# A change to a kernel

A Trainium2 kernel in raw Bass. Each change is traced through the code before it is run; then its result is given, and at the end why.

## The inputs

From the reference program:

~~~python
kernel_name = 'mk_seq_preln_d2_jaxref_r4_8fb818'
~~~

The reference program's inputs, by name, type and shape:

~~~text
L0_attn_hidden_states: float32 [8, 512, 256]
L0_attn_W_q: float32 [256, 256]
L0_attn_W_k: float32 [256, 256]
L0_attn_W_v: float32 [256, 256]
L0_attn_W_b: float32 [256, 4]
L0_attn_conv_w_q: float32 [256, 4]
L0_attn_conv_w_k: float32 [256, 4]
L0_attn_conv_w_v: float32 [256, 4]
L0_attn_fir_short_w: float32 [4, 64, 3]
L0_attn_fir_long_w: float32 [4, 64, 31]
L0_attn_W_fuse1: float32 [1024, 512]
L0_attn_b_fuse1: float32 [512]
L0_attn_W_fuse2: float32 [512, 16]
L0_attn_b_fuse2: float32 [16]
L0_attn_others_log_tau: float32 [4]
L0_attn_norm_w: float32 [64]
L0_attn_W_o: float32 [256, 256]
L0_ffn_gate_w: float32 [8, 256]
L0_ffn_w1: float32 [8, 256, 1024]
L0_ffn_w2: float32 [8, 1024, 256]
L1_attn_W_qkv: float32 [256, 768]
L1_attn_qn_w: float32 [256]
L1_attn_kn_w: float32 [256]
L1_attn_W_out: float32 [256, 256]
L1_attn_b_out: float32 [256]
L1_ffn_w_gate: int32 [768, 256]
L1_ffn_w_up: int32 [768, 256]
L1_ffn_w_down: int32 [256, 768]
~~~

## The kernel

This version passes the check below. Parts that the changes do not touch are left out, as marked.

~~~python
import concourse.bass as bass
from concourse import mybir
from contextlib import ExitStack
F32 = mybir.dt.float32
I32 = mybir.dt.int32
U32 = mybir.dt.uint32
ALU = mybir.AluOpType
ACT = mybir.ActivationFunctionType
AX = mybir.AxisListType
P = 128
B, L, D = 8, 512, 256
NT = L // P
DB = D // P
H, DK = 4, 64
# ... lines 15 to 19 left out
C_EYE = 0
C_CAUSAL = C_EYE + P
C_HEADS = C_CAUSAL + P
C_PAIR = C_HEADS + P + 8
C_ONE = C_PAIR + P
C_MHALF = C_ONE + P
C_ROW0 = C_MHALF + 32
C_END = C_ROW0 + B * E
# ... lines 28 to 40 left out
def spread(ap, axis, n):
    shape = list(ap.shape)
    shape.insert(axis, n)
    return ap.unsqueeze(axis).broadcast_to(shape)
class Maker:
# ... lines 46 to 52 left out
    def sb(self, name, shape, dt=F32):
        return self.ctx.enter_context(self.nc.sbuf_tensor(self.prefix + name, shape, dt))
    def sem(self, name):
# ... lines 56 to 68 stand in the diff
    nc.vector.scalar_tensor_tensor(var[:, 0, :], var[:, 1, :], 0.25, var[:, 2, :], ALU.mult, ALU.add).then_inc(done, 1)
def need(eng, sem, n):
    if n > 0:
        eng.wait_ge(sem, n)
# ... lines 73 to 79 stand in the diff
        mk = Maker(nc, ctx, "a0_")
# ... lines 81 to 87 stand in the diff
        w_route = sb("w_route", [P, DB, P])
# ... lines 89 to 92 left out
        w_f1 = sb("w_f1", [P, 8, 2 * D])
# ... lines 94 to 98 left out
        small_w = sb("small_w", [P, DB, H])
        small_f = sb("small_f", [P, 4, 16])
        xa, xr = sb("xa", [P, NT, D]), sb("xr", [P, NT, D])
        stats, g_stats = sb("stats", [P, NT, 6]), sb("g_stats", [P, NT, 6])
# ... lines 103 to 108 stand in the diff
        q_ch = [sb(f"q_ch{j}", [P, DB, L]) for j in range(2)]
# ... lines 110 to 113 left out
        ss = sb("ss", [P, NT * 8])
        rs = [sb(f"rs{j}", [P, NT, 8]) for j in range(2)]
        br, ns = sb("br", [P, NT, H]), sb("ns", [P, NT, H])
        k_tok = [sb(f"k_tok{j}", [P, NT, D]) for j in range(2)]
        v_tok = [sb(f"v_tok{j}", [P, NT, D]) for j in range(2)]
        vk = sb("vk", [P, NT, H, 2, DK])
        Y = sb("Y", [P, NT * H, P])
        loc = [sb(f"loc{j}", [P, NT, H, P]) for j in range(2)]
# ... lines 122 to 125 left out
        TT = sb("TT", [P, NT * H, P + 64])
        Ta = [TT[0:32, :, P + 32 * g:P + 32 * g + 32] for g in range(2)]
# ... lines 128 to 141 stand in the diff
        lg, ex, wt = sb("lg", [P, NT * H, 4]), sb("ex", [P, NT * H, 4]), sb("wt", [P, NT * H, 4])
        mx, sm, pv = sb("mx", [P, NT * H]), sb("sm", [P, NT * H]), sb("pv", [P, NT * H])
# ... lines 144 to 150 left out
        loaded, gate_w_in, prep, prepared, tau_exp, route_w = (
            sem(n) for n in ("loaded", "gate_w_in", "prep", "prepared", "tau_exp", "route_w"))
        xa_in, xr_in, x1_out, xn_out = sem("xa_in"), sem("xr_in"), sem("x1_out"), sem("xn_out")
        stat_done, mean_ready, rstd_ready, xn_ready = (sem(n) for n in ("stat_done", "mean_ready", "rstd_ready", "xn_ready"))
        xT_ps, xT_ready, z_ps, ez_ready, beta_ready = (sem(n) for n in ("xT_ps", "xT_ready", "z_ps", "ez_ready", "beta_ready"))
        proj_ps, tap3_done, tap_ready, conv_done, pool_conv, silu_done = (
            sem(n) for n in ("proj_ps", "tap3_done", "tap_ready", "conv_done", "pool_conv", "silu_done"))
        kq_ps, sq_ready, k_ready, ss_ready, rs_ready, ns_ready = (
# ... lines 159 to 162 left out
        ta_ps, ta_ready = sem("ta_ps"), sem("ta_ready")
# ... lines 164 to 172 stand in the diff
            sem(n) for n in ("f_ps", "mixa_ready", "mixb_ready", "mix_ready", "osq_ready"))
        so_ready, ro_ready, on_ready = sem("so_ready"), sem("ro_ready"), sem("on_ready")
        oT_ps, oT_ready, y_ps, x1_ready = sem("oT_ps"), sem("oT_ready"), sem("y_ps"), sem("x1_ready")
        g_stat, g_mean_ready, g_rstd_ready, g_xn_ready, rT_ps, rT_ready, sc_ps, sc_ready, g_ex_ready, g_den_ready, prob_done = (
            sem(n) for n in ("g_stat", "g_mean_ready", "g_rstd_ready", "g_xn_ready", "rT_ps", "rT_ready", "sc_ps", "sc_ready",
                             "g_ex_ready", "g_den_ready", "prob_done"))
        def bank(n, lo=0, hi=512):
            return ps[:, n, lo:hi]
        def by_head(ap):
            return ap.rearrange("p (h c) -> p h c", h=H)
# ... lines 183 to 201 left out
        def _(sp):
            with nc.allow_non_contiguous_dma(reason="small parameters"):
# ... lines 204 to 226 left out
                for it in range(B + 2):
# ... lines 228 to 250 left out
                    if b is not None:
                        sp.wait_ge(solved, (b + 1) * NSOLVE)
                        need(sp, TT_in, 64 * b)
                        for half in range(2):
# ... lines 255 to 261 stand in the diff
                sp.wait_ge(xn_out, 16 * B)
# ... lines 263 to 268 left out
        def _(dve):
            nc.vector.memset(w_beta[:].rearrange("p c n -> p (c n)"), 0.0).then_inc(prep, 1)
# ... lines 271 to 278 stand in the diff
                                    normw[:, 0:1], None, ALU.mult).then_inc(prepared, 1)
            dve.wait_ge(route_w, 1)
# ... lines 281 to 300 stand in the diff
                    if s > 1:
# ... lines 302 to 305 left out
            def fir(b, lo, hi):
# ... lines 307 to 364 left out
            def kq_sums(b, p):
                for t in (2 * p, 2 * p + 1):
                    dve.wait_ge(sq_ready, b * 4 + t + 1)
                    nc.vector.reduce_sum(ss[:, 8 * t:8 * t + 8], sq[t % 2][:].rearrange("p (h c) -> p h c", c=DK),
                                         axis=AX.X).then_inc(ss_ready, 1)
                dve.wait_ge(ss_ready, b * 6 + 3 * p + 2)
                nc.vector.tensor_scalar(ss[:, 16 * p:16 * p + 16], ss[:, 16 * p:16 * p + 16], 1e-6, None, ALU.add).then_inc(ss_ready, 1)
            def betas(b):
                dve.wait_ge(ez_ready, b + 1)
                e1 = ez[:].rearrange("p (t h) -> p t h", t=NT)
                nc.vector.tensor_scalar(beta[:], e1, 1.0, None, ALU.add).then_inc(beta_ready, 1)
                dve.wait_ge(beta_ready, 2 * b + 1)
# ... lines 377 to 383 stand in the diff
                dve.wait_ge(ns_ready, 2 * b + 1)
                need(dve, Y_ready, b * 4)
                nc.vector.scalar_tensor_tensor(ns[:], br[:], -1.0, rk, ALU.mult, ALU.mult).then_inc(ns_ready, 1)
            def masked_loc(b, p):
                dve.wait_ge(gl_ps, b * 4 + 2 * p + 2)
                for a in range(2):
                    nc.vector.tensor_tensor(loc[b % 2][:, 2 * p:2 * p + 2, a:H:2, :],
                                            bank(4 + a).rearrange("p (t k c) -> p t k c", t=2, k=2),
                                            spread(causal, 1, 2), ALU.mult).then_inc(loc_ready, 1)
# ... lines 393 to 398 left out
            def o_norm(e, p):
                dve.wait_ge(ro_ready, e * 2 + p + 1)
                for t in (2 * p, 2 * p + 1):
                    nc.vector.tensor_tensor(by_head(o[:, t, :]), by_head(o[:, t, :]),
                                            spread(ro[:, H * t:H * t + H], 2, DK), ALU.mult).then_inc(on_ready, 1)
            def add_out(e, p):
                if p == 0:
                    dve.wait_ge(xr_in, 16 * (e + 1))
                for t in (2 * p, 2 * p + 1):
                    dve.wait_ge(y_ps, e * 4 + t + 1)
                    nc.vector.tensor_tensor(xr[:, t, :], bank(t % 2, D, 2 * D), xr[:, t, :], ALU.add).then_inc(x1_ready, 1)
            def route_stats(e):
                dve.wait_ge(x1_ready, e * NT + NT)
# ... lines 412 to 426 stand in the diff
                dve.wait_ge(sc_ready, e * 3 + 1)
                nc.vector.reduce_max(g_top[:], sc[:], axis=AX.X).then_inc(sc_ready, 1)
                dve.wait_ge(sc_ready, e * 3 + 2)
                nc.vector.tensor_tensor(sc[:], sc[:], spread(g_top[:], 2, E), ALU.subtract).then_inc(sc_ready, 1)
            def route_prob(r):
                dve.wait_ge(g_ex_ready, r + 1)
                nc.vector.reduce_sum(g_den[:], g_ex[:], axis=AX.X).then_inc(g_den_ready, 1)
                dve.wait_ge(g_den_ready, r * 2 + 1)
# ... lines 435 to 451 stand in the diff
                for half in range(2):
                    nc.vector.memset(spare[64 * half:64 * half + 64, half:512:34], 1.0).then_inc(solved, 1)
# ... lines 454 to 461 left out
            def join(b, d, e, r):
                k = [FIR_EARLY]
                def rest_of(n):
                    if d is not None:
                        fir(d, k[0], k[0] + n)
                        k[0] += n
# ... lines 468 to 490 left out
                rest_of(4)
                if e is not None:
                    mix_sum(e, 2)
# ... lines 494 to 557 stand in the diff
            def conv(b, m):
# ... lines 559 to 564 left out
            def mixb_of(e, t):
# ... lines 566 to 571 left out
                ins.then_inc(mixb_ready, 1)
                pool.wait_ge(mixb_ready, e * 8 + 2 * t + 1)
                pool.tensor_tensor(mixb[t % 2][:, 0, :], mixb[t % 2][:, 0, :], mixb[t % 2][:, 1, :], ALU.add).then_inc(mixb_ready, 1)
# ... lines 575 to 590 stand in the diff
                need(pool, t_out, b * 32)
# ... lines 592 to 596 left out
                for k in range(31):
# ... lines 598 to 604 left out
                    pool.tensor_tensor(m, spread(Yp[:, k + 1:32, k], 1, c), spread(Tp[:, 0:c, k], 2, r), ALU.mult).then_inc(solved, 1)
# ... lines 606 to 612 stand in the diff
                for t in range(NT):
                    pool.tensor_tensor(vk[:, t, :, 1, :], by_head(k_tok[b % 2][:, t, :]), spread(ns[:, t, :], 2, DK), ALU.mult).then_inc(vk_ready, 1)
                    pool.tensor_tensor(vk[:, t, :, 0, :], by_head(v_tok[b % 2][:, t, :]), spread(br[:, t, :], 2, DK), ALU.mult).then_inc(vk_ready, 1)
            def join(b, d, e, r):
# ... lines 617 to 625 left out
                    mixb_of(e, 3)
# ... lines 627 to 634 stand in the diff
                if b:
                    solve(b, e)
                elif b == 0:
                    norm_pow(1)
                if b is not None:
                    vk_of(b)
                elif e is not None:
                    route_pow(e)
# ... lines 643 to 645 left out
        def _(act):
            act.wait_ge(loaded, 16 * NLOAD)
            nc.scalar.activation(rtau[:], rtau[:], ACT.Exp).then_inc(tau_exp, 1)
            def tap3(b, m):
                act.wait_ge(proj_ps, b * 6 + PROJ.index(m) + 1)
                nc.scalar.activation(ch(b, m), bank(PROJ_BANK[m]), ACT.Copy, scale=conv_w[:, m, 3:4]).then_inc(tap3_done, 1)
                if m in on_pool:
                    need(act, pool_conv, b * 6 + 3 * on_pool[m])
                    for k in range(1, 4):
                        nc.scalar.activation(tap[:, k - 1, 0:L - k], bank(PROJ_BANK[m], 0, L - k), ACT.Copy,
                                             scale=conv_w[:, m, 3 - k:4 - k]).then_inc(tap_ready, 1)
# ... lines 657 to 682 left out
            def t32_out(d):
                for g in range(2):
                    act.wait_ge(t32_ps, 2 * d + g + 1)
                    q = slice(64 * g, 64 * g + 32)
                    nc.scalar.activation(TT[q, :, 64 * g + 32:64 * g + 64], ps[q, 6 + g, :].rearrange("p (n c) -> p n c", c=32),
                                         ACT.Copy).then_inc(t32_ready, 1)
            def half_out(d, src_ps, dst, done):
                for g in range(2):
# ... lines 691 to 706 stand in the diff
                    nc.scalar.activation(osq[:, t, :], o[:, t, :], ACT.Square).then_inc(osq_ready, 1)
            def oT_out(e, t):
                act.wait_ge(oT_ps, e * 4 + t + 1)
                nc.scalar.activation(oT[t % 2][:].rearrange("p a c -> p (a c)"), bank(t % 2, 0, D), ACT.Copy).then_inc(oT_ready, 1)
            def join(b, d, e, r):
# ... lines 712 to 767 left out
                if b is not None:
# ... lines 769 to 776 stand in the diff
                if b is not None:
                    scaled_Y(b, 2)
                    scaled_Y(b, 3)
                if d is not None:
                    wT_out(d, 0)
                    wT_out(d, 1)
# ... lines 783 to 810 stand in the diff
            mm = nc.tensor.matmul
# ... lines 812 to 831 left out
            def project(b, m, e):
                if m in (4, 5) and e is not None:
                    pe.wait_ge(mixa_ready, e * 4 + 2 + m - 4 + 1)
                for c in range(DB):
                    ins = mm(bank(PROJ_BANK[m]), w_qkv[:, c, m * P:(m + 1) * P], xT[b % 2][:, c, :], start=c == 0, stop=c == DB - 1)
                ins.then_inc(proj_ps, 1)
            def f_of(e, t):
# ... lines 839 to 845 stand in the diff
                                                  firT[e % 2][:, kind, c, t * P:(t + 1) * P], eye)
# ... lines 847 to 895 left out
            def gram(b, p, bk):
# ... lines 897 to 904 left out
                for t in (2 * p, 2 * p + 1):
                    for hb in range(DB):
                        for a in range(2):
                            r = slice(64 * a, 64 * a + 64)
                            at = (t % 2) * 2 * P + hb * P
# ... lines 910 to 929 stand in the diff
                if t >= 2:
                    pe.wait_ge(x1_ready, e * 4 + t - 1)
                elif b is not None:
# ... lines 933 to 936 left out
            def out_mm(e, t):
                pe.wait_ge(oT_ready, e * 4 + t + 1)
                for c in range(DB):
                    ins = mm(bank(t % 2, D, 2 * D), oT[t % 2][:, c, :], w_o[:, c, :], start=c == 0, stop=c == 1)
                ins.then_inc(y_ps, 1)
            def hidden(d, m, lo, hi):
# ... lines 943 to 975 stand in the diff
                pe.wait_ge(d_ready, d * 4 + t + 1)
                if t:
                    pe.wait_ge(dT_ready, d * 4 + t)
                for c in range(DB):
                    ins = nc.tensor.transpose(bank(7, (t % 2) * D + c * P, (t % 2) * D + (c + 1) * P), d_tok[:, t, c * P:(c + 1) * P], eye)
                ins.then_inc(dT_ps, 1)
            def route_T(e, c):
                pe.wait_ge(g_xn_ready, e * 4 + 4)
                if c:
                    pe.wait_ge(rT_ready, e * 2 + c)
                for t in range(NT):
                    ins = nc.tensor.transpose(bank(7, t * P, (t + 1) * P), gxn[:, t, c * P:(c + 1) * P], eye)
                ins.then_inc(rT_ps, 1)
# ... lines 989 to 994 left out
            def join(b, d, e, r):
# ... lines 996 to 1043 left out
                if b is not None:
                    pe.wait_ge(silu_done, b * 6 + 6)
                    v_T(b, 0)
# ... lines 1047 to 1054 stand in the diff
                    out_T(e, 0, b)
                    out_T(e, 1, b)
                if d is not None:
                    w_T(d, 0)
                    w_T(d, 1)
                if e is not None:
                    out_mm(e, 0)
# ... lines 1062 to 1129 stand in the diff
                            if t == 0:
                                pe.wait_ge(hid_ready, d * 4 + c + 1)
                            ins = mm(bank(6, t * P, (t + 1) * P), hidT[:, c, t * P:(t + 1) * P], w_f2[:, c, :], start=c == 0, stop=c == 3)
# ... lines 1133 to 1138 left out
        sb, sem = mk.sb, mk.sem
# ... lines 1140 to 1224 left out
        eye = const[:, C_EYE:C_EYE + P]
# ... lines 1226 to 1238 left out
        sb, sem = mk.sb, mk.sem
        mhalf = const[:, C_MHALF:C_MHALF + NT]
# ... lines 1241 to 1244 left out
        stats = sb("stats", [P, NT, 6])
        mean, var, rstd = sb("mean", [P, NT]), sb("var", [P, 3, NT]), sb("rstd", [P, NT])
        xn, f_in = sb("xn", [P, NT, D]), sb("f_in", [P, NT, D])
# ... lines 1248 to 1267 left out
        stat_done, mean_ready, rstd_ready, xn_ready, xT_ps, xT_ready = (
            sem(n) for n in ("stat_done", "mean_ready", "rstd_ready", "xn_ready", "xT_ps", "xT_ready"))
# ... lines 1270 to 1276 left out
        g_ps, g_ready, u_ps, h_ready, y_ps, y_ready = (
            sem(n) for n in ("g_ps", "g_ready", "u_ps", "h_ready", "y_ps", "y_ready"))
        stored = [sem(f"stored{j}") for j in range(3)]
        mm = nc.tensor.matmul
        block = ctx.enter_context(nc.Block())
        def bank(n, lo=0, hi=512):
            return ps[:, n, lo:hi]
# ... lines 1284 to 1331 left out
            def hidden(f, m):
                dve.wait_ge(u_ps, f * HB + m + 1)
                dve.wait_ge(g_ready, f * HB + m + 1)
                if m == 0:
                    dve.wait_ge(y_ps, f * NT)
                nc.vector.tensor_tensor(hT[:, m, :], bank(6 + m % 2), gs[:, m % 2, :], ALU.mult).then_inc(h_ready, 1)
# ... lines 1338 to 1384 left out
            def norm_rows(n):
                dve.wait_ge(mean_ready, (n + 1) * MERGE)
                dve.wait_ge(rstd_ready, n + 1)
                dve.wait_ge(xT_ps, n * 2)
                for t in range(NT):
                    nc.vector.tensor_scalar(xn[:, t, :], xw[n % 3][:, t, :], mean[:, t:t + 1], rstd[:, t:t + 1],
                                            ALU.subtract, ALU.mult).then_inc(xn_ready, 1)
# ... lines 1392 to 1698 left out
            def out_mm(n, t):
                pe.wait_ge(oT_ready, n * NT + t + 1)
                for c in range(DB):
                    ins = mm(bank(t % 2, D, 2 * D), oT[t % 2][:, c, :], wout[:, c, :], start=c == 0, stop=c == DB - 1)
                ins.then_inc(wo_ps, 1)
# ... lines 1704 to 1824 left out
        const = mk.sb("const", [P, C_END])
        ps = ctx.enter_context(nc.psum_tensor("ps", [P, 8, 512], F32))
# ... lines 1827 to 1861 left out
~~~

## The check

Each version is built for the chip and then run in the instruction-level simulator with its race detector on. The run must end, and the outputs must be finite and agree with the reference within bounds. A version can fail by a data race, a semaphore race, a deadlock, NaN or inf, wrong values, a read of memory that it has not written, or a refusal by the build. The simulator fills memory that was never written with NaN and refuses most reads of bytes that still belong to an earlier tile.

## Change 1, to the kernel above

~~~diff
--- before.py
+++ after.py
@@ -56,13 +56,13 @@
         self.sems.append(self.nc.alloc_semaphore(self.prefix + name))
         return self.sems[-1]
 MERGE = 7
-def merge_stats(nc, dve, stats, mean, var, done, i):
+def merge_stats(nc, dve, stats, mean, var, done, i, half=0.5):
     ev, od = stats[:, :, 1], stats[:, :, 4]
     nc.vector.tensor_tensor(mean[:], ev, od, ALU.add).then_inc(done, 1)
     nc.vector.tensor_tensor(var[:, 1, :], ev, od, ALU.subtract).then_inc(done, 1)
     nc.vector.tensor_tensor(var[:, 2, :], stats[:, :, 2], stats[:, :, 5], ALU.add).then_inc(done, 1)
     dve.wait_ge(done, i * MERGE + 3)
-    nc.vector.tensor_scalar(mean[:], mean[:], 0.5, None, ALU.mult).then_inc(done, 1)
+    nc.vector.tensor_scalar(mean[:], mean[:], half, None, ALU.mult).then_inc(done, 1)
     nc.vector.tensor_scalar(var[:, 2, :], var[:, 2, :], 1.0 / D, 1e-5, ALU.mult, ALU.add).then_inc(done, 1)
     nc.vector.tensor_tensor(var[:, 1, :], var[:, 1, :], var[:, 1, :], ALU.mult).then_inc(done, 1)
     dve.wait_ge(done, i * MERGE + 6)
@@ -73,7 +73,8 @@
 PROJ = (2, 3, 0, 1, 4, 5)
 PROJ_BANK = (4, 5, 2, 3, 0, 1)
 NFIR = 2 * (TAPS_S + TAPS_L)
-FIR_EARLY = 20
+FIR_EARLY = 24
+FIR_JOIN = 15
 NSOLVE = 3 + 2 * 31
 def attention0(nc, A, const, x_in, ps, prob, xn_dram, acc_dram, y_dram, t_dram):
     with ExitStack() as ctx:
@@ -81,7 +82,6 @@
         sb, sem = mk.sb, mk.sem
         eye = const[:, C_EYE:C_EYE + P]
         causal = spread(const[:, C_CAUSAL:C_CAUSAL + P], 1, 2)
-        same_head = spread(const[:, C_PAIR:C_PAIR + P], 1, DB)
         mhalf = const[:, C_MHALF:C_MHALF + 32]
         w_qkv = sb("w_qkv", [P, DB, 3 * D])
         w_beta = sb("w_beta", [P, DB, P])
@@ -103,6 +103,7 @@
         mean, g_mean = sb("mean", [P, NT]), sb("g_mean", [P, NT])
         var, g_var = sb("var", [P, 3, NT]), sb("g_var", [P, 3, NT])
         rstd, g_rstd = sb("rstd", [P, NT]), sb("g_rstd", [P, NT])
+        off, g_off = sb("off", [P, NT]), sb("g_off", [P, NT])
         xn, gxn = sb("xn", [P, NT, D]), sb("gxn", [P, NT, D])
         xT = [sb(f"xT{j}", [P, DB, L]) for j in range(2)]
         k_ch = sb("k_ch", [P, DB, L])
@@ -128,14 +129,14 @@
         Z32 = [spare[0:32, 512 * g:512 * g + 512].rearrange("p (n c) -> p n c", c=32) for g in range(2)]
         Z64 = Yp[0:64].rearrange("p a b -> p (a b)").rearrange("p (n c) -> p n c", c=64)
         T11 = spare[0:64].rearrange("p (n c) -> p n c", c=64)
-        w_tok = [sb(f"w_tok{j}", [P, D]) for j in range(2)]
-        nwT = [sb(f"nwT{t}", [P, DB, P]) for t in range(NT)]
+        nwT = sb("nwT", [P, NT, DB, P])
         uadj = sb("uadj", [P, NT, D])
-        S = [sb("S", [P, DB, P]), w_tok[1][:].rearrange("p (a c) -> p a c", a=DB)]
+        S = sb("S", [P, 2, DB, P])
         d_tok = sb("d_tok", [P, NT, D])
         dT = sb("dT", [P, DB, L])
         firT = [sb(f"firT{j}", [P, 2, DB, L]) for j in range(2)]
         hidT = sb("hidT", [P, 4, L])
+        w_tok = hidT[:, 0:2, :].rearrange("p j (k d) -> p (j k) d", k=2)
         mixa = [hidT[:, j, :].rearrange("p (k d) -> p k d", k=2) for j in range(2)]
         mixb = [hidT[:, 2 + j, :].rearrange("p (k d) -> p k d", k=2) for j in range(2)]
         o = dT[:].rearrange("p c l -> p (c l)").rearrange("p (t d) -> p t d", t=NT)
@@ -164,9 +165,9 @@
         z32_ps, z32_ready, t32_ps, t32_ready = (sem(n) for n in ("z32_ps", "z32_ready", "t32_ps", "t32_ready"))
         t11_ps, t11_ready, z64_ps, z64_ready, t64_ps, t64_ready = (
             sem(n) for n in ("t11_ps", "t11_ready", "z64_ps", "z64_ready", "t64_ps", "t64_ready"))
-        uw_ps, w_ready, u_in, wT_ps, wT_ready = sem("uw_ps"), sem("w_ready"), sem("u_in"), sem("wT_ps"), sem("wT_ready")
-        ws_ps, u_ready, o_ps, d_ready, s_ps, s_ready, dT_ps, dT_ready = (
-            sem(n) for n in ("ws_ps", "u_ready", "o_ps", "d_ready", "s_ps", "s_ready", "dT_ps", "dT_ready"))
+        w_ps, w_ready, wT_ps, wT_ready = sem("w_ps"), sem("w_ready"), sem("wT_ps"), sem("wT_ready")
+        u_ps, u_ready, o_ps, d_ready, s_ps, s_ready, dT_ps, dT_ready = (
+            sem(n) for n in ("u_ps", "u_ready", "o_ps", "d_ready", "s_ps", "s_ready", "dT_ps", "dT_ready"))
         fir_step, hid_ps, hid_ready, lg_ps = sem("fir_step"), sem("hid_ps"), sem("hid_ready"), sem("lg_ps")
         ml_ready, ex_ready, wt_ready = sem("ml_ready"), sem("ex_ready"), sem("wt_ready")
         f_ps, mixa_ready, mixb_ready, mix_ready, osq_ready = (
@@ -255,7 +256,7 @@
                             sp.dma_start(t_dram[:, :, half:32:2, :].rearrange("q n c i -> (q n) c i"),
                                          Tp[64 * half:64 * half + 64]).then_inc(t_out, 16)
                         sp.wait_ge(t_out, 32 * (b + 1))
-                        need(sp, uw_ps, 4 * b)
+                        need(sp, u_ps, 4 * b)
                         for q in range(4):
                             sp.dma_start(TT[32 * q:32 * q + 32, :, 32 * q:32 * q + 32], t_dram[q].rearrange("n j i -> j n i")).then_inc(TT_in, 16)
                 sp.wait_ge(x1_out, 16 * B)
@@ -271,8 +272,9 @@
             nc.vector.memset(w_route[:].rearrange("p c n -> p (c n)"), 0.0).then_inc(prep, 1)
             nc.vector.memset(w_f2[:].rearrange("p c n -> p (c n)"), 0.0).then_inc(prep, 1)
             nc.vector.memset(TT[:].rearrange("p n c -> p (n c)"), 0.0).then_inc(prep, 1)
+            nc.vector.memset(S[:].rearrange("p j a c -> p (j a c)"), 0.0).then_inc(prep, 1)
             dve.wait_ge(loaded, 16 * NLOAD)
-            dve.wait_ge(prep, 4)
+            dve.wait_ge(prep, 5)
             nc.vector.tensor_copy(w_beta[:, :, 0:H], small_w[:]).then_inc(prepared, 1)
             nc.vector.tensor_copy(w_f2[:, :, 0:16], small_f[:]).then_inc(prepared, 1)
             nc.vector.tensor_scalar(w_o[:].rearrange("p c n -> p (c n)"), w_o[:].rearrange("p c n -> p (c n)"),
@@ -281,20 +283,13 @@
             nc.vector.tensor_copy(w_route[:, :, 0:E], bank(7, 0, DB * E).rearrange("p (c e) -> p c e", c=DB)).then_inc(prepared, 1)
             dve.wait_ge(tau_exp, 1)
             nc.vector.reciprocal(rtau[:], rtau[:]).then_inc(prep, 1)
-            dve.wait_ge(prep, 5)
+            dve.wait_ge(prep, 6)
             def norm_stats(b):
                 dve.wait_ge(xa_in, 16 * (b + 1))
                 for t in range(NT):
                     nc.vector.bn_stats(stats[:, t, :], xa[:, t, :]).then_inc(stat_done, 1)
                 dve.wait_ge(stat_done, b * NT + NT)
-                merge_stats(nc, dve, stats, mean, var, mean_ready, b)
-            def norm_rows(b):
-                dve.wait_ge(mean_ready, b * MERGE + MERGE)
-                dve.wait_ge(rstd_ready, b + 1)
-                need(dve, xT_ps, b * 2)
-                for t in range(NT):
-                    nc.vector.tensor_scalar(xn[:, t, :], xa[:, t, :], mean[:, t:t + 1], rstd[:, t:t + 1],
-                                            ALU.subtract, ALU.mult).then_inc(xn_ready, 1)
+                merge_stats(nc, dve, stats, mean, var, mean_ready, b, half=-0.5)
             def conv(b, m):
                 dve.wait_ge(tap3_done, b * 6 + PROJ.index(m) + 1)
                 for s in range(1, 4):
@@ -377,7 +372,7 @@
                 nc.vector.reciprocal(beta[:], beta[:]).then_inc(beta_ready, 1)
             def scales(b):
                 rk = rs[b % 2][:, :, 0:H]
-                dve.wait_ge(rs_ready, b * 2 + 2)
+                dve.wait_ge(rs_ready, b * 3 + 2)
                 dve.wait_ge(beta_ready, 2 * b + 2)
                 need(dve, vk_ready, b * 8)
                 nc.vector.tensor_tensor(br[:], beta[:], rk, ALU.mult).then_inc(ns_ready, 1)
@@ -412,15 +407,7 @@
                 for t in range(NT):
                     nc.vector.bn_stats(g_stats[:, t, :], xr[:, t, :]).then_inc(g_stat, 1)
                 dve.wait_ge(g_stat, e * NT + NT)
-                merge_stats(nc, dve, g_stats, g_mean, g_var, g_mean_ready, e)
-            def route_rows(e):
-                dve.wait_ge(g_mean_ready, e * MERGE + MERGE)
-                dve.wait_ge(g_rstd_ready, e + 1)
-                need(dve, xn_out, 16 * e)
-                need(dve, rT_ps, 2 * e)
-                for t in range(NT):
-                    nc.vector.tensor_scalar(gxn[:, t, :], xr[:, t, :], g_mean[:, t:t + 1], g_rstd[:, t:t + 1],
-                                            ALU.subtract, ALU.mult).then_inc(g_xn_ready, 1)
+                merge_stats(nc, dve, g_stats, g_mean, g_var, g_mean_ready, e, half=-0.5)
             def route_scores(e):
                 dve.wait_ge(sc_ps, e + 1)
                 nc.vector.tensor_copy(sc[:], bank(7).rearrange("p (t e) -> p t e", t=NT)[:, :, 0:E]).then_inc(sc_ready, 1)
@@ -435,17 +422,6 @@
                 nc.vector.reciprocal(g_den[:], g_den[:]).then_inc(g_den_ready, 1)
                 dve.wait_ge(g_den_ready, r * 2 + 2)
                 nc.vector.tensor_tensor(prob[:, :, r * E:(r + 1) * E], g_ex[:], spread(g_den[:], 2, E), ALU.mult).then_inc(prob_done, 1)
-            def scan_u(d, t):
-                dve.wait_ge(ws_ps, d * 3 + t)
-                dve.wait_ge(u_in, d * 4 + 4)
-                nc.vector.tensor_tensor(uadj[:, t, :], bank(0, 0, D), uadj[:, t, :], ALU.add).then_inc(u_ready, 1)
-            def scan(d, t):
-                if t < NT - 1:
-                    dve.wait_ge(s_ps, d * 3 + t + 1)
-                    nc.vector.tensor_tensor(S[t % 2][:], bank(6, 0, D).rearrange("p (a c) -> p a c", a=DB), same_head, ALU.mult).then_inc(s_ready, 1)
-                dve.wait_ge(o_ps, d * 4 + t + 1)
-                nc.vector.tensor_tensor(by_head(d_tok[:, t, :]), by_head(bank(1, 0, D)),
-                                        spread(rs[d % 2][:, t, H:2 * H], 2, DK), ALU.mult).then_inc(d_ready, 1)
             def solve_first():
                 nc.vector.memset(spare[:, 0:512], 0.0).then_inc(solved, 1)
                 dve.wait_ge(solved, 1)
@@ -494,64 +470,40 @@
                     mix_sum(e, 3)
                 if b is not None:
                     kq_sums(b, 0)
+                    kq_sums(b, 1)
                     conv(b, 5)
-                    kq_sums(b, 1)
                 if e is not None:
                     o_norm(e, 0)
+                if b is not None:
+                    scales(b)
+                if e is not None:
                     o_sums(e, 1)
+                rest_of(4)
+                if e is not None:
+                    o_norm(e, 1)
+                if b is not None:
+                    masked_loc(b, 0)
+                rest_of(4)
+                if e is not None:
+                    add_out(e, 0)
+                if b is not None:
+                    masked_loc(b, 1)
                 rest_of(3)
-                if b is not None:
-                    scales(b)
-                if e is not None:
-                    o_norm(e, 1)
-                if b is not None:
-                    masked_loc(b, 0)
-                rest_of(8)
-                if e is not None:
-                    add_out(e, 0)
-                rest_of(10)
                 if e is not None:
                     add_out(e, 1)
                     route_stats(e)
-                if b is not None:
-                    masked_loc(b, 1)
                 if b is not None and b + 1 < B:
                     norm_stats(b + 1)
             def main(b, d, e, nxt):
-                k = [0]
-                def more(n):
-                    if b is not None:
-                        fir(b, k[0], k[0] + n)
-                        k[0] += n
-                at = [FIR_EARLY + 25]
-                def last(n):
-                    fir(d, at[0], min(at[0] + n, NFIR))
-                    at[0] += n
-                if d is not None:
-                    scan(d, 0)
-                    last(5)
-                    scan_u(d, 1)
-                    last(5)
-                    scan(d, 1)
-                    last(5)
-                    scan_u(d, 2)
-                    last(3)
-                    scan(d, 2)
-                    last(5)
-                    scan_u(d, 3)
-                if e is not None:
-                    route_rows(e)
-                if nxt is not None:
-                    norm_rows(nxt)
-                if d is not None:
-                    scan(d, 3)
+                if d is not None:
+                    fir(d, FIR_EARLY + FIR_JOIN, NFIR)
                 if b == 0:
                     solve_first()
-                more(FIR_EARLY)
+                if b is not None:
+                    fir(b, 0, FIR_EARLY)
                 if e is not None:
                     route_scores(e)
             norm_stats(0)
-            norm_rows(0)
             stages(join, main)
         @block.gpsimd
         def _(pool):
@@ -575,16 +527,23 @@
             def norm_pow(b):
                 pool.wait_ge(mean_ready, b * MERGE + MERGE)
                 pool.tensor_tensor(rstd[:], var[:, 0, :], mhalf[:, 0:NT], ALU.pow).then_inc(rstd_ready, 1)
+                pool.wait_ge(rstd_ready, 2 * b + 1)
+                pool.tensor_tensor(off[:], mean[:], rstd[:], ALU.mult).then_inc(rstd_ready, 1)
             def o_pow(e, p):
                 pool.wait_ge(so_ready, e * 6 + 3 * p + 3)
                 pool.tensor_tensor(ro[:, 8 * p:8 * p + 8], so[:, 8 * p:8 * p + 8], mhalf[:, 0:8], ALU.pow).then_inc(ro_ready, 1)
-            def kq_pow(b, p):
+            def k_pow(b, p):
                 pool.wait_ge(ss_ready, b * 6 + 3 * p + 3)
-                pool.tensor_tensor(rs[b % 2][:, 2 * p:2 * p + 2, :], ss[:, 16 * p:16 * p + 16].rearrange("p (t h) -> p t h", t=2),
-                                   mhalf[:, 0:16].rearrange("p (t h) -> p t h", t=2), ALU.pow).then_inc(rs_ready, 1)
+                pool.tensor_tensor(rs[b % 2][:, 2 * p:2 * p + 2, 0:H], ss[:, 16 * p:16 * p + 16].rearrange("p (t h) -> p t h", t=2)[:, :, 0:H],
+                                   mhalf[:, 0:8].rearrange("p (t h) -> p t h", t=2), ALU.pow).then_inc(rs_ready, 1)
+            def q_pow(b):
+                pool.tensor_tensor(rs[b % 2][:, :, H:2 * H], ss[:].rearrange("p (t h) -> p t h", t=NT)[:, :, H:2 * H],
+                                   mhalf[:, 0:16].rearrange("p (t h) -> p t h", t=NT), ALU.pow).then_inc(rs_ready, 1)
             def route_pow(e):
                 pool.wait_ge(g_mean_ready, e * MERGE + MERGE)
                 pool.tensor_tensor(g_rstd[:], g_var[:, 0, :], mhalf[:, 0:NT], ALU.pow).then_inc(g_rstd_ready, 1)
+                pool.wait_ge(g_rstd_ready, 2 * e + 1)
+                pool.tensor_tensor(g_off[:], g_mean[:], g_rstd[:], ALU.mult).then_inc(g_rstd_ready, 1)
             def solve(b, e):
                 n = b * NSOLVE
                 need(pool, t64_ps, b * 2)
@@ -606,7 +565,7 @@
                     pool.wait_ge(solved, n + 4 + 2 * k)
                     pool.tensor_tensor(Tp[:, 0:c, k + 1:32], Tp[:, 0:c, k + 1:32], m, ALU.add).then_inc(solved, 1)
             def vk_of(b):
-                need(pool, uw_ps, b * 4)
+                need(pool, u_ps, b * 4)
                 pool.wait_ge(ns_ready, 2 * b + 2)
                 pool.wait_ge(k_ready, b * 4 + 4)
                 pool.wait_ge(v_ready, b * 2 + 2)
@@ -627,8 +586,9 @@
                 if b is not None:
                     conv(b, 4)
                 if b is not None:
-                    kq_pow(b, 0)
-                    kq_pow(b, 1)
+                    k_pow(b, 0)
+                    k_pow(b, 1)
+                    q_pow(b)
                 if e is not None:
                     o_pow(e, 1)
             def main(b, d, e, nxt):
@@ -691,16 +651,48 @@
                     act.wait_ge(src_ps, 2 * d + g + 1)
                     nc.scalar.activation(dst[:, 8 * g:8 * g + 8, :], ps[0:64, 6 + g, :].rearrange("p (n c) -> p n c", c=64),
                                          ACT.Copy).then_inc(done, 1)
-            def uw_out(d, t):
-                uw = by_head(bank(6 + t % 2))
-                act.wait_ge(uw_ps, d * 4 + t + 1)
-                if t >= 2:
-                    act.wait_ge(wT_ps, d * 4 + t - 1)
-                nc.scalar.activation(by_head(w_tok[t % 2][:]), uw[:, :, DK:2 * DK], ACT.Copy).then_inc(w_ready, 1)
-                nc.scalar.activation(by_head(uadj[:, t, :]), uw[:, :, 0:DK], ACT.Copy).then_inc(u_in, 1)
-            def wT_out(d, t):
-                act.wait_ge(wT_ps, d * 4 + t + 1)
-                nc.scalar.activation(nwT[t][:].rearrange("p a c -> p (a c)"), bank(6 + t % 2, 0, D), ACT.Copy).then_inc(wT_ready, 1)
+            def w_out(d, g, e):
+                act.wait_ge(w_ps, d * 2 + g + 1)
+                if e is not None:
+                    act.wait_ge(mix_ready, e * 8 + 8)
+                nc.scalar.activation(w_tok[:, 2 * g:2 * g + 2, :], bank(6 + g).rearrange("p (t c) -> p t c", t=2), ACT.Copy).then_inc(w_ready, 1)
+            def wT_out(d, g):
+                act.wait_ge(wT_ps, d * 2 + g + 1)
+                nc.scalar.activation(nwT[:, 2 * g:2 * g + 2, :, :].rearrange("p t a c -> p (t a c)"), bank(6 + g), ACT.Copy).then_inc(wT_ready, 1)
+            def u_out(d, t):
+                act.wait_ge(u_ps, d * 4 + t + 1)
+                nc.scalar.activation(uadj[:, t, :], bank(0 if t else 7, 0, D), ACT.Copy).then_inc(u_ready, 1)
+            def s_out(d, t):
+                act.wait_ge(s_ps, d * 3 + t + 1)
+                for a in range(2):
+                    q = slice(64 * a, 64 * a + 64)
+                    ins = nc.scalar.activation(S[q, t % 2, :, 64 * a:64 * a + 64], ps[q, 6, 0:D].rearrange("p (a c) -> p a c", a=DB)[:, :, 64 * a:64 * a + 64], ACT.Copy)
+                ins.then_inc(s_ready, 1)
+            def d_out(d, t, e):
+                act.wait_ge(o_ps, d * 4 + t + 1)
+                if t == 0:
+                    act.wait_ge(rs_ready, d * 3 + 3)
+                    if e is not None:
+                        act.wait_ge(mixb_ready, e * 8 + 8)
+                for h in range(H):
+                    at = h * DK
+                    ins = nc.scalar.activation(d_tok[:, t, at:at + DK], bank(1, at, at + DK), ACT.Copy, scale=rs[d % 2][:, t, H + h:H + h + 1])
+                ins.then_inc(d_ready, 1)
+            def dT_out(d, t):
+                act.wait_ge(dT_ps, d * 4 + t + 1)
+                nc.scalar.activation(dT[:, :, t * P:(t + 1) * P], bank(7, (t % 2) * D, (t % 2 + 1) * D).rearrange("p (a c) -> p a c", a=DB),
+                                     ACT.Copy).then_inc(dT_ready, 1)
+            def norm_rows(b):
+                act.wait_ge(rstd_ready, 2 * b + 2)
+                need(act, xT_ps, b * 2)
+                for t in range(NT):
+                    nc.scalar.activation(xn[:, t, :], xa[:, t, :], ACT.Identity, bias=off[:, t:t + 1], scale=rstd[:, t:t + 1]).then_inc(xn_ready, 1)
+            def route_rows(e):
+                act.wait_ge(g_rstd_ready, 2 * e + 2)
+                need(act, xn_out, 16 * e)
+                need(act, rT_ps, 2 * e)
+                for t in range(NT):
+                    nc.scalar.activation(gxn[:, t, :], xr[:, t, :], ACT.Identity, bias=g_off[:, t:t + 1], scale=g_rstd[:, t:t + 1]).then_inc(g_xn_ready, 1)
             def out_squares(e, p):
                 for t in (2 * p, 2 * p + 1):
                     act.wait_ge(mix_ready, e * 8 + 2 * t + 2)
@@ -769,8 +761,8 @@
                     scaled_Y(b, 0)
                     scaled_Y(b, 1)
                 if d is not None:
-                    uw_out(d, 0)
-                    uw_out(d, 1)
+                    w_out(d, 0, e)
+                    w_out(d, 1, e)
                 if e is not None:
                     oT_out(e, 0)
                     oT_out(e, 1)
@@ -783,28 +775,38 @@
                 if e is not None:
                     oT_out(e, 2)
                     oT_out(e, 3)
-                if d is not None:
-                    uw_out(d, 2)
-                    uw_out(d, 3)
-                    wT_out(d, 2)
-                    wT_out(d, 3)
             def main(b, d, e, nxt):
                 if d is not None:
-                    for t in range(NT):
-                        act.wait_ge(dT_ps, d * 4 + t + 1)
-                        nc.scalar.activation(dT[:, :, t * P:(t + 1) * P], bank(7, (t % 2) * D, (t % 2 + 1) * D).rearrange("p (a c) -> p a c", a=DB),
-                                             ACT.Copy).then_inc(dT_ready, 1)
-                    if e is not None:
-                        route_out(e)
+                    u_out(d, 0)
+                    s_out(d, 0)
+                    d_out(d, 0, e)
+                    u_out(d, 1)
+                    s_out(d, 1)
+                    d_out(d, 1, e)
+                    u_out(d, 2)
+                    dT_out(d, 0)
+                    s_out(d, 2)
+                    d_out(d, 2, e)
+                    u_out(d, 3)
+                    dT_out(d, 1)
+                    d_out(d, 3, e)
+                    dT_out(d, 2)
+                    dT_out(d, 3)
+                if e is not None:
+                    route_rows(e)
+                if nxt is not None:
+                    norm_rows(nxt)
+                if e is not None:
+                    route_out(e)
+                if d is not None:
                     for m in range(4):
                         act.wait_ge(hid_ps, d * 4 + m + 1)
                         nc.scalar.activation(hidT[:, m, :], bank(2 + m), ACT.Gelu, bias=b_f1[:, m:m + 1]).then_inc(hid_ready, 1)
-                elif e is not None:
-                    route_out(e)
             def route_out(e):
                 for c in range(DB):
                     act.wait_ge(rT_ps, e * 2 + c + 1)
                     nc.scalar.activation(rT[:, c, :], bank(7), ACT.Copy).then_inc(rT_ready, 1)
+            norm_rows(0)
             stages(join, main)
         @block.tensor
         def _(pe):
@@ -839,7 +841,7 @@
                 if t >= 2:
                     pe.wait_ge(mixa_ready, e * 4 + t - 1)
                 else:
-                    pe.wait_ge((u_ready, d_ready)[t], (e * 3 + 3, e * 4 + 4)[t])
+                    pe.wait_ge((u_ready, d_ready)[t], e * 4 + 4)
                 for kind in range(2):
                     for c in range(DB):
                         ins = nc.tensor.transpose(bank(t % 2, (2 * kind + c) * P, (2 * kind + c + 1) * P),
@@ -910,20 +912,21 @@
                             ins = mm(ps[:, bk + a, at:at + P], k_ch[r, hb, t * P:(t + 1) * P], other[r, hb, t * P:(t + 1) * P],
                                      start=True, stop=True)
                 ins.then_inc(gl_ps, 1)
-            def u_w(d, t):
-                if t == 0:
+            def w_of(d, g):
+                if g == 0:
                     pe.wait_ge(t64_ready, 2 * d + 2)
                     pe.wait_ge(vk_ready, d * 8 + 8)
-                if t >= 2:
-                    pe.wait_ge(wT_ready, d * 4 + t - 1)
-                for h in range(H):
-                    ins = mm(bank(6 + t % 2, h * P, (h + 1) * P), TT[:, t * H + h, 0:P], vk[:, t, h, :, :].rearrange("p k c -> p (k c)"), start=True, stop=True)
-                ins.then_inc(uw_ps, 1)
-            def w_T(d, t):
-                pe.wait_ge(w_ready, d * 4 + t + 1)
-                pe.wait_ge(u_in, d * 4 + t + 1)
-                for hb in range(DB):
-                    ins = nc.tensor.transpose(bank(6 + t % 2, hb * P, (hb + 1) * P), w_tok[t % 2][:, hb * P:(hb + 1) * P], eye)
+                for t in (2 * g, 2 * g + 1):
+                    for h in range(H):
+                        at = t % 2 * D + h * DK
+                        ins = mm(bank(6 + g, at, at + DK), TT[:, t * H + h, 0:P], vk[:, t, h, 1, :], start=True, stop=True)
+                ins.then_inc(w_ps, 1)
+            def w_T(d, g):
+                pe.wait_ge(w_ready, d * 2 + g + 1)
+                for t in (2 * g, 2 * g + 1):
+                    for hb in range(DB):
+                        at = t % 2 * D + hb * P
+                        ins = nc.tensor.transpose(bank(6 + g, at, at + P), w_tok[:, t, hb * P:(hb + 1) * P], eye)
                 ins.then_inc(wT_ps, 1)
             def out_T(e, t, b):
                 pe.wait_ge(on_ready, e * 4 + t + 1)
@@ -943,33 +946,41 @@
                 gate_in = [xT[d % 2][:, 0, :], xT[d % 2][:, 1, :], firT[d % 2][:, 0, 0, :], firT[d % 2][:, 0, 1, :],
                            firT[d % 2][:, 1, 0, :], firT[d % 2][:, 1, 1, :], dT[:, 0, :], dT[:, 1, :]]
                 for c in range(lo, hi):
-                    ins = mm(bank(2 + m), w_f1[:, c, m * P:(m + 1) * P], gate_in[c], start=c == 0, stop=c == 7)
+                    ins = mm(bank(2 + m), w_f1[:, c, m * P:(m + 1) * P], gate_in[c], start=c == 0, stop=c == 5)
                 return ins
-            def scan_ws(d, t):
+            def u_of(d, t, e):
+                if t == 1 and e is not None:
+                    pe.wait_ge(x1_ready, e * 4 + 4)
+                if t >= 2:
+                    pe.wait_ge(u_ready, d * 4 + t)
+                for h in range(H):
+                    at = h * DK
+                    ins = mm(bank(0 if t else 7, at, at + DK), TT[:, t * H + h, 0:P], vk[:, t, h, 0, :], start=h == 0, stop=t == 0, skip_group_check=True)
+                if t == 0:
+                    ins.then_inc(u_ps, 1)
+            def u_less(d, t):
                 pe.wait_ge(s_ready, d * 3 + t)
-                pe.wait_ge(wT_ready, d * 4 + 4)
-                if t >= 2:
-                    pe.wait_ge(u_ready, d * 3 + t - 1)
                 for hb in range(DB):
-                    ins = mm(bank(0, hb * P, (hb + 1) * P), nwT[t][:, hb, :], S[(t - 1) % 2][:, hb, :], start=True, stop=True)
-                ins.then_inc(ws_ps, 1)
-            def scan_out(d, t):
+                    at = hb * P
+                    ins = mm(bank(0, at, at + P), nwT[:, t, hb, :], S[:, (t - 1) % 2, hb, :], start=False, stop=True, skip_group_check=True)
+                ins.then_inc(u_ps, 1)
+            def scan_s(d, t):
+                pe.wait_ge(u_ready, d * 4 + t + 1)
+                for hb in range(DB):
+                    ins = mm(bank(6, hb * P, (hb + 1) * P), k_tok[d % 2][:, t, hb * P:(hb + 1) * P], uadj[:, t, hb * P:(hb + 1) * P],
+                             start=t == 0 and hb == 0, stop=t == NT - 2 and hb == DB - 1, skip_group_check=True)
+                ins.then_inc(s_ps, 1)
+            def scan_o(d, t):
+                pe.wait_ge(u_ready, d * 4 + t + 1)
                 if t:
                     pe.wait_ge(d_ready, d * 4 + t)
-                    pe.wait_ge(u_ready, d * 3 + t)
-                else:
-                    pe.wait_ge(u_in, d * 4 + 4)
-                if t < NT - 1:
-                    for hb in range(DB):
-                        ins = mm(bank(6, hb * P, (hb + 1) * P), k_tok[d % 2][:, t, hb * P:(hb + 1) * P], uadj[:, t, hb * P:(hb + 1) * P],
-                                 start=t == 0 and hb == 0, stop=t == NT - 2 and hb == DB - 1, skip_group_check=True)
-                    ins.then_inc(s_ps, 1)
                 for hb in range(DB):
+                    at = hb * P
                     if t:
-                        mm(bank(1, hb * P, (hb + 1) * P), q_ch[d % 2][:, hb, t * P:(t + 1) * P], S[(t - 1) % 2][:, hb, :], start=True, stop=False, skip_group_check=True)
+                        mm(bank(1, at, at + P), q_ch[d % 2][:, hb, t * P:(t + 1) * P], S[:, (t - 1) % 2, hb, :], start=True, stop=False, skip_group_check=True)
                     for a in range(2):
                         h = 2 * hb + a
-                        ins = mm(bank(1, h * DK, (h + 1) * DK), loc[d % 2][:, t, h, :], uadj[:, t, h * DK:(h + 1) * DK],
+                        ins = mm(bank(1, at + a * DK, at + (a + 1) * DK), loc[d % 2][:, t, h, :], uadj[:, t, h * DK:(h + 1) * DK],
                                  start=t == 0, stop=True, skip_group_check=True)
                 ins.then_inc(o_ps, 1)
             def d_T(d, t):
@@ -1047,8 +1058,8 @@
                     v_T(b, 1)
                     gram(b, 0, 4)
                 if d is not None:
-                    u_w(d, 0)
-                    u_w(d, 1)
+                    w_of(d, 0)
+                    w_of(d, 1)
                 if b is not None:
                     gram(b, 1, 2)
                 if e is not None:
@@ -1062,68 +1073,70 @@
                     out_mm(e, 1)
                 if b is not None:
                     gram(b, 1, 4)
-                if d is not None:
-                    u_w(d, 2)
-                    u_w(d, 3)
                 if e is not None:
                     out_T(e, 2, b)
                     out_T(e, 3, b)
-                if e is not None:
-                    out_mm(e, 2)
-                    out_mm(e, 3)
-                if d is not None:
-                    w_T(d, 2)
-                    w_T(d, 3)
-            def main(b, d, e, nxt):
                 if d is not None:
                     if d == 0:
                         pe.wait_ge(gate_w_in, 16)
-                    if e is not None:
-                        pe.wait_ge(x1_ready, e * 4 + 4)
-                    pe.wait_ge(wT_ready, d * 4 + 4)
-                    scan_out(d, 0)
                     if b is not None:
                         pe.wait_ge(Y_ready, b * 4 + 4)
                     hidden(d, 0, 0, 2)
+                if e is not None:
+                    out_mm(e, 2)
+                    out_mm(e, 3)
+            def main(b, d, e, nxt):
+                if d is not None:
+                    pe.wait_ge(wT_ready, d * 2 + 2)
+                    u_of(d, 0, e)
                     hidden(d, 1, 0, 2)
-                    scan_ws(d, 1)
+                    scan_s(d, 0)
                     if b is not None:
                         pe.wait_ge(loc_ready, b * 4 + 4)
                     hidden(d, 2, 0, 2)
-                    d_T(d, 0)
+                    u_of(d, 1, e)
+                    u_less(d, 1)
+                    scan_o(d, 0)
                     hidden(d, 3, 0, 2)
-                    scan_out(d, 1)
+                    scan_s(d, 1)
+                    scan_o(d, 1)
+                    u_of(d, 2, e)
                     pe.wait_ge(fir_step, d * NFIR + 4 * TAPS_S)
                     hidden(d, 0, 2, 4)
-                    scan_ws(d, 2)
+                    u_less(d, 2)
+                    d_T(d, 0)
                     hidden(d, 1, 2, 4)
+                    scan_s(d, 2)
+                    scan_o(d, 2)
+                    u_of(d, 3, e)
+                    hidden(d, 2, 2, 3)
+                    u_less(d, 3)
                     d_T(d, 1)
-                    hidden(d, 2, 2, 4)
-                    scan_out(d, 2)
-                    hidden(d, 3, 2, 4)
-                    scan_ws(d, 3)
+                    hidden(d, 2, 3, 4)
+                    scan_o(d, 3)
+                    hidden(d, 3, 2, 3)
+                    d_T(d, 2)
+                    d_T(d, 3)
+                    hidden(d, 3, 3, 4)
+                    pe.wait_ge(dT_ready, d * 4 + 4)
+                    hidden(d, 0, 6, 8)
+                    hidden(d, 1, 6, 8)
+                if e is not None:
+                    route_T(e, 0)
+                if d is not None:
+                    hidden(d, 2, 6, 8)
+                    hidden(d, 3, 6, 8)
+                if e is not None:
+                    route_T(e, 1)
+                if d is not None:
                     pe.wait_ge(fir_step, (d + 1) * NFIR)
-                    hidden(d, 0, 4, 6)
-                    d_T(d, 2)
-                    hidden(d, 1, 4, 6)
-                    scan_out(d, 3)
-                    hidden(d, 2, 4, 6)
-                    hidden(d, 3, 4, 5)
-                    d_T(d, 3)
-                    hidden(d, 3, 5, 6)
-                    pe.wait_ge(dT_ready, d * 4 + 4)
-                if e is not None:
-                    route_T(e, 0)
-                if d is not None:
-                    for m in range(4):
-                        hidden(d, m, 6, 8).then_inc(hid_ps, 1)
-                        if m == 1 and e is not None:
-                            route_T(e, 1)
-                elif e is not None:
-                    route_T(e, 1)
+                    hidden(d, 0, 4, 6).then_inc(hid_ps, 1)
+                    hidden(d, 1, 4, 6).then_inc(hid_ps, 1)
                 if e is not None:
                     route_scores(e)
                 if d is not None:
+                    hidden(d, 2, 4, 6).then_inc(hid_ps, 1)
+                    hidden(d, 3, 4, 6).then_inc(hid_ps, 1)
                     pe.wait_ge(s_ready, d * 3 + 3)
                     for t in range(NT):
                         for c in range(4):
~~~

### Trace

1. Diff, in order:
 - `merge_stats`: new argument `half`.
 - `FIR_EARLY` 20→24; new `FIR_JOIN = 15`.
 - `same_head` dropped; `off`/`g_off` added; `w_tok` becomes a view of hidT[0:2]; `nwT` and `S` become single tensors.
 - Semaphores uw_ps, u_in, ws_ps become w_ps, u_ps.
 - SP: the TT reload waits on u_ps.
 - DVE: S memset, prep counts 5 and 6; norm_rows, route_rows and scan removed; scales waits `b * 3 + 2`; join and main reordered.
 - Pool: second op in norm_pow and route_pow; k_pow and q_pow; vk_of waits on u_ps.
 - ACT: w_out, wT_out, u_out, s_out, d_out, dT_out, norm_rows, route_rows; main reordered.
 - PE: w_of, w_T, u_of, u_less, scan_s, scan_o; hidden reordered, `stop=c == 5`; hidden(d,0,0,2) moves into join.

2. Statistics sign. `half=-0.5` makes mean hold −mean; off = mean·rstd = −mean·rstd. ACT Identity computes rstd·x + off = (x−mean)·rstd, the old value. The variance path never reads mean. rstd_ready rises twice per trip: Pool waits 2b+1 before reading rstd, and ACT waits 2b+2. For b=0 the values are 1 and 2; for b=7, 15 and 16. Per-partition bias and scale pointers are legal on ScalarE.

3. Does merge_stats(b+1) overwrite mean before Pool reads it? ACT's rows wait 2b+2, xn_ready feeds PE, and the projections feed DVE before norm_stats(b+1) at the end of join. The order holds. For the route side, DVE route_scores(e) waits sc_ps, which descends from g_xn_ready, before the next route_stats.

4. FIR ranges. Printed rest_of calls are now 4+4+4+3 = 15, matching FIR_JOIN. The old ones were 4+3+8+10 = 25, matching the old constant, so no left-out call exists. Main covers `FIR_EARLY + FIR_JOIN` = 39 up to NFIR, with no gap or overlap.

5. rs. Each b gives rs_ready three increments: k_pow, k_pow, q_pow. scales needs only the k halves, 3b+2; d_out needs the q half, 3d+3. Shapes: k_pow [P,2,4] with mhalf 0:8, q_pow [P,4,4] with mhalf 0:16. Could DVE rewrite ss for b+1 while q_pow(b) still reads it, since scales(b) no longer waits for it? q_pow(b) precedes the norm pow of b+1 on Pool. Each Q7 core takes its share in order, and completion needs all eight cores. That completion leads through ACT norm_rows(b+1), PE and the squares to kq_sums(b+1). Ordered.

6. The w path. w_tok lies on mixa's bytes. w_out waits `mix_ready, e * 8 + 8`, so the last mix_sum has read mixa. Gelu rewrites hidT only after hid_ps, which PE issues after w_T. Bank 6+g holds 2·256 = 512 columns, exactly one bank. w_of waits t64_ready, so half_out has left banks 6 and 7; w_T waits w_ready before overwriting; u_of(d,0) in bank 7 and scan_s in bank 6 follow `wT_ready, d * 2 + 2`.

7. u in PSUM. For t=0, h=0 has start=True, which clears the whole bank's bits; h=1..3 then overwrite clear columns. For t≥1, u_of writes bank 0 that way and u_less adds with start=False on set bits, giving u + nwT·S. The Trainium skill's PSUM page states exactly these bit rules. u_of(1) waits x1_ready for add_out's reads of bank 0; u_of(2) waits u_ready 4d+2 and u_of(3) 4d+3, so ACT has drained the bank. Between a t's two parts nothing else starts in bank 0.

8. S and bank 6. scan_s(0) starts at hb=0 only; t=1 and 2 add. Can scan_s(1) write while s_out(0) reads? It waits u_ready 4d+2, which needs u_less(1), which waits s_ready 3d+1. Closed; t=2 likewise through 3d+2. s_out writes only 64×64 diagonal blocks; the off-diagonal zeros come from the new memset, and `dve.wait_ge(prep, 5)` counts five memsets, with the reciprocal as sixth. s_out(2) rewrites slot 0 after scan_o(1), earlier on PE than scan_s(2).

9. Bank 1 and bank 7. scan_o(t) waits d_ready 4d+t, so d_out has read bank 1. d_T(0) writes bank 7 after d_ready 4d+1, behind u_out(0) on ACT. d_T(t) waits dT_ready 4d+t. route_T follows dT_ready 4d+4. d_tok is overwritten after mixb_ready 8e+8.

10. Is there a cycle between ACT and PE in main? ACT: u0 s0 d0 u1 s1 d1 u2 dT0 s2 d2 u3 dT1 d3 dT2 dT3. scan_o(0) is issued before scan_s(1), so d0 cannot hold u1. scan_s(2) needs u2 behind d1, whose scan_o(1) is out. u_less(3) needs s2 behind dT0, and d_T(0) is out. scan_o(3) needs u3 behind d2, whose scan_o(2) is out. d_T(3) needs d3 and dT2; both sources are out. ACT then does route_rows, norm_rows and route_out before gelu, while PE issues route_T before the last hidden parts. No cycle.

11. hidden. Each m receives 0–2, 2–4, 6–8, 4–6 (m=2 and 3 in pieces); c=0 starts, c=5 is last, and hid_ps follows it. The early hidden(d,0,0,2) uses bank 2 after Y_ready 4b+4, after gram(b,1,2) has been read; scaled_Y 2 and 3 precede the oT_out calls that later PE work needs.

12. Reuse. vk_of and the TT reload wait u_ps 4b; u_ps reaches 4(d+1) after u_less(d,3), later than the last read of vk and TT. f_of waits u_ready 4e+4, matching four increments now.

13. DVE join order. kq_sums(b,1) now precedes conv(b,5). If ACT did silu of 5 before the squares of t=2,3, the two would lock; those ACT lines are left out. The sums need only q and k transposes, while v_T alone is printed behind silu_done 6. masked_loc(b,1) waits on gram(b,1,4), issued before out_T(e,2), so add_out(e,1) is not cut off. SBUF shrinks by about 1 KiB.

14. The riskiest printed access is the split accumulation in bank 0 beside ACT's drains, closed by `pe.wait_ge(u_ready, d * 4 + t)` and the s_ready wait. The residue is the unseen ACT order in join, which would give a deadlock. The printed lines point to a pass.

Verdict before the run: it passes the check (chance of passing: 77 in 100).

### Result

The version passed the check. It also gave the right result on a Trainium2 chip.

## Why change 1 passed

A near version failed with a data race:

~~~text
PsumBankConflict: PSUM bank conflict (core 0): PE WRITE(ps) and the earlier PE WRITE(ps) both use PSUM bank 0, partitions 0-31, and nothing orders them: the earlier instruction is PE instruction #359 and engine PE is only synchronized with PE instructions through #348. PSUM collision: two Tensor Engine matmuls from different row tiles (stationary operands at SBUF partitions 0 and 64, tiling mode 64x128) write the same PSUM bank quadrant (partitions 0-127 and 0-127) without ordering. The PE array runs different row tiles of one tiling mode concurrently; on trn2 this is NRT error 1004 (PSUM_COLLISION) at 4 or more fp32 columns per matmul and silently wrong sums at 1-2 columns.
[cut]
~~~

From that version to this one (the hunks that bear on the fault; 7 others are left out):

~~~diff
--- before.py
+++ after.py
@@ -133,5 +132,5 @@
         nwT = sb("nwT", [P, NT, DB, P])
         uadj = sb("uadj", [P, NT, D])
-        S = sb("S", [P, 2, DB, DK])
+        S = sb("S", [P, 2, DB, P])
         d_tok = sb("d_tok", [P, NT, D])
         dT = sb("dT", [P, DB, L])
@@ -274,6 +273,7 @@
             nc.vector.memset(w_f2[:].rearrange("p c n -> p (c n)"), 0.0).then_inc(prep, 1)
             nc.vector.memset(TT[:].rearrange("p n c -> p (n c)"), 0.0).then_inc(prep, 1)
+            nc.vector.memset(S[:].rearrange("p j a c -> p (j a c)"), 0.0).then_inc(prep, 1)
             dve.wait_ge(loaded, 16 * NLOAD)
-            dve.wait_ge(prep, 4)
+            dve.wait_ge(prep, 5)
             nc.vector.tensor_copy(w_beta[:, :, 0:H], small_w[:]).then_inc(prepared, 1)
             nc.vector.tensor_copy(w_f2[:, :, 0:16], small_f[:]).then_inc(prepared, 1)
@@ -662,10 +662,10 @@
             def u_out(d, t):
                 act.wait_ge(u_ps, d * 4 + t + 1)
-                nc.scalar.activation(uadj[:, t, :], bank(0, t % 2 * D, (t % 2 + 1) * D), ACT.Copy).then_inc(u_ready, 1)
+                nc.scalar.activation(uadj[:, t, :], bank(0 if t else 7, 0, D), ACT.Copy).then_inc(u_ready, 1)
             def s_out(d, t):
                 act.wait_ge(s_ps, d * 3 + t + 1)
                 for a in range(2):
                     q = slice(64 * a, 64 * a + 64)
-                    ins = nc.scalar.activation(S[q, t % 2, :, :], ps[q, 6, 0:D].rearrange("p (a c) -> p a c", a=DB)[:, :, 64 * a:64 * a + 64], ACT.Copy)
+                    ins = nc.scalar.activation(S[q, t % 2, :, 64 * a:64 * a + 64], ps[q, 6, 0:D].rearrange("p (a c) -> p a c", a=DB)[:, :, 64 * a:64 * a + 64], ACT.Copy)
                 ins.then_inc(s_ready, 1)
             def d_out(d, t, e):
@@ -953,36 +953,39 @@
                     pe.wait_ge(x1_ready, e * 4 + 4)
                 if t >= 2:
-                    pe.wait_ge(u_ready, d * 4 + t - 1)
+                    pe.wait_ge(u_ready, d * 4 + t)
                 for h in range(H):
-                    at = t % 2 * D + h * DK
-                    ins = mm(bank(0, at, at + DK), TT[:, t * H + h, 0:P], vk[:, t, h, 0, :], start=h == 0, stop=t == 0, skip_group_check=True)
+                    at = h * DK
+                    ins = mm(bank(0 if t else 7, at, at + DK), TT[:, t * H + h, 0:P], vk[:, t, h, 0, :], start=h == 0, stop=t == 0, skip_group_check=True)
                 if t == 0:
                     ins.then_inc(u_ps, 1)
             def u_less(d, t):
                 pe.wait_ge(s_ready, d * 3 + t)
-                for h in range(H):
-                    r, at = slice(64 * (h % 2), 64 * (h % 2) + 64), t % 2 * D + h * DK
-                    ins = mm(bank(0, at, at + DK), nwT[r, t, h // 2, :], S[r, (t - 1) % 2, h // 2, :], start=False, stop=True, skip_group_check=True)
+                for hb in range(DB):
+                    at = hb * P
+                    ins = mm(bank(0, at, at + P), nwT[:, t, hb, :], S[:, (t - 1) % 2, hb, :], start=False, stop=True, skip_group_check=True)
                 ins.then_inc(u_ps, 1)
-            def scan_out(d, t, e):
+            def scan_s(d, t):
                 pe.wait_ge(u_ready, d * 4 + t + 1)
-                if t < NT - 1:
-                    for hb in range(DB):
-                        ins = mm(bank(6, hb * P, (hb + 1) * P), k_tok[d % 2][:, t, hb * P:(hb + 1) * P], uadj[:, t, hb * P:(hb + 1) * P],
-                                 start=t == 0 and hb == 0, stop=t == NT - 2 and hb == DB - 1, skip_group_check=True)
-                    ins.then_inc(s_ps, 1)
-                if t >= 2:
-                    pe.wait_ge(d_ready, d * 4 + t - 1)
-                for h in range(H):
-                    r, at = slice(64 * (h % 2), 64 * (h % 2) + 64), t % 2 * D + h * DK
+                for hb in range(DB):
+                    ins = mm(bank(6, hb * P, (hb + 1) * P), k_tok[d % 2][:, t, hb * P:(hb + 1) * P], uadj[:, t, hb * P:(hb + 1) * P],
+                             start=t == 0 and hb == 0, stop=t == NT - 2 and hb == DB - 1, skip_group_check=True)
+                ins.then_inc(s_ps, 1)
+            def scan_o(d, t):
+                pe.wait_ge(u_ready, d * 4 + t + 1)
+                if t:
+                    pe.wait_ge(d_ready, d * 4 + t)
+                for hb in range(DB):
+                    at = hb * P
                     if t:
-                        mm(bank(1, at, at + DK), q_ch[d % 2][r, h // 2, t * P:(t + 1) * P], S[r, (t - 1) % 2, h // 2, :], start=True, stop=False, skip_group_check=True)
-                    ins = mm(bank(1, at, at + DK), loc[d % 2][:, t, h, :], uadj[:, t, h * DK:(h + 1) * DK],
-                             start=t == 0, stop=True, skip_group_check=True)
+                        mm(bank(1, at, at + P), q_ch[d % 2][:, hb, t * P:(t + 1) * P], S[:, (t - 1) % 2, hb, :], start=True, stop=False, skip_group_check=True)
+                    for a in range(2):
+                        h = 2 * hb + a
+                        ins = mm(bank(1, at + a * DK, at + (a + 1) * DK), loc[d % 2][:, t, h, :], uadj[:, t, h * DK:(h + 1) * DK],
+                                 start=t == 0, stop=True, skip_group_check=True)
                 ins.then_inc(o_ps, 1)
             def d_T(d, t):
                 pe.wait_ge(d_ready, d * 4 + t + 1)
-                if t >= 2:
-                    pe.wait_ge(dT_ready, d * 4 + t - 1)
+                if t:
+                    pe.wait_ge(dT_ready, d * 4 + t)
                 for c in range(DB):
                     ins = nc.tensor.transpose(bank(7, (t % 2) * D + c * P, (t % 2) * D + (c + 1) * P), d_tok[:, t, c * P:(c + 1) * P], eye)
~~~

The place most likely to break is bank 0, where `u_less` adds to what `u_of` left. The near version did this per head: `nwT[r, t, h // 2, :]` with `r` starting at partition 0 or 64, all four heads writing one bank. Its message reports exactly that shape: bank 0, stationary operands at partitions 0 and 64, tiling mode 64x128. The pair is likely two `u_less` matmuls of neighbouring heads, since near `scan_out` sliced `q_ch` and `S` the same way but wrote bank 1; the message printed here reports no conflict there.

The deciding rule is in the message and the PSUM skill page: different row tiles of one tiling mode run concurrently and may not write one bank quadrant unordered. Disjoint columns and queue order do not help.

The passing line is `mm(bank(0, at, at + P), nwT[:, t, hb, :], S[:, (t - 1) % 2, hb, :], start=False, ...)`: it contracts all 128 partitions, so no second row tile exists. It gives each head's own product only because `S` is block diagonal: the new memset zeroes `S`, and `s_out` writes only `S[q, t % 2, :, 64 * a:64 * a + 64]`. `scan_o` does likewise with `q_ch[d % 2][:, hb, ...]`. `gram` still uses two row tiles, protected by separate banks, `ps[:, bk + a, at:at + P]`.

The trace in hindsight. Steps 7 and 8 carried the decision: the accumulate bits in bank 0, the waits around them, and the off-diagonal zeros from the memset. Step 14 named the right bank. The gap is that no step asked where the stationary operands start, so the row-tile rule was never tested; the full-partition `nwT[:, t, hb, :]` that meets it went unremarked. Step 13 left the order of ACT's join open, and steps 3 and 11 also leaned on left-out lines; the run ended with right values, so no deadlock arose from them.

To carry over. When per-head matmuls of one tiling mode share a PSUM bank quadrant, check the start partition of each stationary operand: 64-row slices at 0 and 64 need separate banks or quadrants, or real ordering. If they are merged into one full contraction, check that the off-diagonal blocks are zeroed and stay zero.
